# A change to a kernel

A Trainium2 kernel in raw Bass. Each change is traced through the code before it is run; then its result is given, and at the end why.

## The inputs

From the reference program:

~~~python
kernel_name = 'mk_conv_seq_d2_conv_nchw128_r2_a7c1d2'
~~~

The reference program's inputs, by name, type and shape:

~~~text
x: float32 [4, 64, 32, 32]
L0_conv_norm_w: float32 [64]
L0_conv_norm_b: float32 [64]
L0_conv_Wq: float32 [64, 64]
L0_conv_bq: float32 [64]
L0_conv_Wk: float32 [64, 64]
L0_conv_bk: float32 [64]
L0_conv_Wv: float32 [64, 64]
L0_conv_bv: float32 [64]
L0_conv_Wo: float32 [64, 64]
L0_conv_bo: float32 [64]
L1_conv_gamma: float32 [64]
L1_conv_beta: float32 [64]
L1_conv_wq: float32 [64, 64]
L1_conv_bq: float32 [64]
L1_conv_wk: float32 [64, 64]
L1_conv_bk: float32 [64]
L1_conv_wv: float32 [64, 64]
L1_conv_bv: float32 [64]
L1_conv_wo: float32 [64, 64]
L1_conv_bo: float32 [64]
~~~

## The kernel

This version passes the check below. Lines that stand in the diff are not repeated here, as marked.

~~~python
from contextlib import ExitStack
import concourse.bass as bass
from concourse import mybir
ALU = mybir.AluOpType
ACT = mybir.ActivationFunctionType
AX = mybir.AxisListType
F32 = mybir.dt.float32
F32R = mybir.dt.float32r
P = 128
C = P // 2
WA = WB = 0
WQ, WK = WA, WA + C
NORM_W, NORM_B, BIAS_QK = P, P + 1, P + 2
VAL_T = P + 3
OUT_W = VAL_T + P
BIAS_O, BIAS_V = OUT_W + P, OUT_W + P + 1
LAYER_COLS = OUT_W + P + 2
# ... lines 18 to 35 stand in the diff
        def psum(name, shape):
            return ctx.enter_context(nc.psum_tensor(name, shape, F32))
        def sem(name):
            return ctx.enter_context(nc.semaphore(name))
        xs = sb("xs", [P, (LAYERS + 1) * B * HALF])
        layer = [sb(f"layer{n}", [P, LAYER_COLS]) for n in range(LAYERS)]
        wvo = [sb(f"wvo{n}", [P, P]) for n in range(LAYERS)]
        out_const = [sb(f"out_const{n}", [P, 1]) for n in range(LAYERS)]
# ... lines 44 to 69 stand in the diff
        attn = [sb(f"attn{b}", [P, HALF]) for b in range(2)]
        den = sb("den", [P, HALF])
        rden = sb("rden", [P, HALF])
        ps_scores = [psum(f"ps_scores{b}", [P, N]) for b in range(2)]
        ps_max = psum("ps_max", [P, N])
        ps_attn = psum("ps_attn", [P, HALF])
        ps_misc = psum("ps_misc", [P, HALF])
        x_in = [sem(f"x_in{b}") for b in range(B)]
        params_in = [sem(f"params_in{n}") for n in range(LAYERS)]
        consts_in = sem("consts_in")
        ones_set = sem("ones_set")
        half_set = sem("half_set")
# ... lines 82 to 114 stand in the diff
        den_copied = sem("den_copied")
        attn_copied = sem("attn_copied")
        rden_done = sem("rden_done")
# ... lines 118 to 155 stand in the diff
            def store(image, parts):
                unit = UNITS - B + image
                for part in range(parts):
                    sp.wait_ge(final_done, unit + 1 + part)
                    cols = slice(part * HALF // parts, (part + 1) * HALF // parts)
# ... lines 161 to 173 stand in the diff
                    store(w - 1 - B, 1)
            store(B - 1, CHUNKS)
            sp.wait_ge(stored, 16 * (B - 1 + CHUNKS))
        @block.gpsimd
        def _(pool):
            pool.memset(ones[:, :], 1.0).then_inc(ones_set, 1)
# ... lines 180 to 207 stand in the diff
                pool.wait_ge(attn_copied, u + 1)
                for c in range(CHUNKS):
                    cols = chunk(c)
                    pool.wait_ge(rden_done, CHUNKS * u + c + 1)
                    pool.tensor_tensor(a[:, cols], a[:, cols], rden[:, cols], ALU.mult).then_inc(normed, 1)
                    pool.wait_ge(normed, u + c + 1)
                    pool.tensor_tensor(xs[:, at + cols.start:at + cols.stop], a[:, cols],
                                       xs[:, u * HALF + cols.start:u * HALF + cols.stop],
# ... lines 216 to 240 stand in the diff
                    act.activation(bias_q[n][rows, :], layer[n][0:C, BIAS_QK:BIAS_QK + 1], ACT.Copy)
# ... lines 242 to 260 stand in the diff
            def bias_x(u):
                act.wait_ge(setup_done, u // B + 1)
# ... lines 263 to 270 stand in the diff
            def exp(u, t):
# ... lines 272 to 278 stand in the diff
                if u:
                    act.wait_ge(rden_done, CHUNKS * u)
                act.activation(den[:, :], ps_misc[:, :], ACT.Copy).then_inc(den_copied, 1)
# ... lines 282 to 310 stand in the diff
                    copy_v(w + 2)
                exp(w, 4)
                exp(w, 5)
                if prep:
                    bias_x(w + 2)
                if w + 1 < UNITS:
                    stage_max(w + 1)
                exp(w, 6)
                exp(w, 7)
# ... lines 320 to 375 stand in the diff
                dve.wait_ge(wvo_zero, n + 1)
                for half in range(2):
                    rows = slice(half * C, half * C + C)
                    dve.tensor_copy(wvo[n][rows, half * C:half * C + C], ps_attn[rows, 0:C])
                dve.tensor_scalar(out_const[n][:, :], ps_attn[:, C:C + 1],
                                  layer[n][:, BIAS_O:BIAS_O + 1], None, ALU.add).then_inc(setup_done, 1)
            def add_late(t):
                dve.wait_ge(exp_done, TILES * LAST + t + 1)
                if t == EARLY + 1:
                    dve.wait_ge(den_mm, LAST)
                    first = probs[EARLY]
                else:
# ... lines 388 to 464 stand in the diff
            dve.wait_ge(normed, LAST)
            dve.wait_ge(den_mm, UNITS)
            for c in range(CHUNKS):
                dve.reciprocal(rden[:, chunk(c)], ps_misc[:, chunk(c)]).then_inc(rden_done, 1)
        @block.tensor
        def _(pe):
# ... lines 471 to 487 stand in the diff
                pe.matmul(k[first, :], p[second, WK:WK + C], h[second, :], start=True, stop=True).then_inc(proj_mm, 1)
            def project_v(u):
                for j in range(JS):
# ... lines 491 to 513 stand in the diff
                ps = ps_scores[t % 2]
# ... lines 515 to 529 stand in the diff
                if t == 0:
                    pe.wait_ge(v_copied, u + 1)
                    if u:
                        pe.wait_ge(attn_copied, u)
                pe.wait_ge(exp_done, TILES * u + t + 1)
                n, j = divmod(t, JS)
                v = vals[u % RING][:, j * P + n * C:j * P + n * C + C]
                for half, cols in enumerate(halves()):
                    mm = pe.matmul(ps_attn[half * C:(half + 1) * C, :], v, probs[t][:, cols],
# ... lines 539 to 545 stand in the diff
                mm.then_inc(den_mm, 1)
# ... lines 547 to 553 stand in the diff
                    pe.wait_ge(exp_done, TILES * UNITS)
                summed = (prob_sum[LAST % 2], LATE, probs[TILES - 1])[part]
                for half, cols in enumerate(halves()):
                    mm = pe.matmul(ps_misc[half * C:(half + 1) * C, :], ones[:, :], summed[:, cols],
                                   start=(part == 0), stop=(part == 2))
                if part == 2:
                    mm.then_inc(den_mm, 1)
            def setup(n):
                p = layer[n]
                pe.wait_ge(params_in[n], 16)
                pe.matmul(ps_attn[:, 0:C], p[0:C, VAL_T:VAL_T + P], p[0:C, OUT_W:OUT_W + C], start=True, stop=True)
                pe.matmul(ps_attn[:, C:C + 1], p[0:C, OUT_W:OUT_W + P], p[0:C, BIAS_V:BIAS_V + 1],
# ... lines 566 to 639 stand in the diff
                    if w:
                        pe.wait_ge(den_copied, w)
                    project_v(w + 2)
                values(w, 0)
# ... lines 644 to 651 stand in the diff
                values(w, 2)
                values(w, 3)
                if nxt:
                    if prep:
                        pe.wait_ge(v_copied, w + 3)
                    elif w:
                        pe.wait_ge(den_copied, w)
                    turn_max(w + 1)
                next_max(8)
                scores(w, 6)
                scores(w, 7)
                next_max(9)
                values(w, 4)
                values(w, 5)
            denominators_last(0)
            values(LAST, 6)
            denominators_last(1)
            denominators_last(2)
            values(LAST, 7)
def pack_layer(np, wq, wk, bq, bk, v_rows, o_cols, bv, bo, norm_w, norm_b):
    C = wq.shape[0]
    p = np.zeros((P, LAYER_COLS), wq.dtype)
    for half, at in enumerate((WA, WB)):
        rows = slice(half * C, half * C + C)
        p[rows, at:at + C] = wq
        p[rows, at + C:at + P] = wk
        p[rows, NORM_W] = norm_w
        p[rows, NORM_B] = norm_b
        p[rows, BIAS_QK] = (bq, bk)[half]
        p[rows, BIAS_O] = bo
        p[0:C, VAL_T + half * C:VAL_T + half * C + C] = v_rows
        p[0:C, OUT_W + half * C:OUT_W + half * C + C] = o_cols
    p[0:C, BIAS_V] = bv
    return p
def kernel(**inputs):
    import numpy as np
    import concourse.bacc as bacc
    from concourse.bass_utils import run_bass_kernel_spmd
    a = {k: np.asarray(v) for k, v in inputs.items()}
    x = a["x"]
    B, C, H, W = x.shape
    half = H * W // 2
    xh = np.ascontiguousarray(x.reshape(B, C, 2, half).transpose(0, 2, 1, 3).reshape(B, 2 * C, half))
    g0 = lambda n: a["L0_conv_" + n]
    g1 = lambda n: a["L1_conv_" + n]
    layers = np.stack([
        pack_layer(np, g0("Wq"), g0("Wk"), g0("bq"), g0("bk"), g0("Wv").T, g0("Wo"), g0("bv"), g0("bo"),
                   g0("norm_w"), g0("norm_b")),
        pack_layer(np, g1("wq").T, g1("wk").T, g1("bq"), g1("bk"), g1("wv"), g1("wo").T, g1("bv"), g1("bo"),
                   g1("gamma"), g1("beta")),
    ])
    per_group = C // 32
    group = np.arange(P) % C // per_group
    consts = np.concatenate([np.eye(P), (group[:, None] == group[None, :]) / (4 * per_group)], 1).astype(np.float32)
    nc = bacc.Bacc("TRN2", target_bir_lowering=False, num_devices=1)
    arrays = {"x_dram": xh, "layers_dram": layers, "consts_dram": consts}
    aps = [nc.dram_tensor(k, v.shape, F32, kind="ExternalInput").ap() for k, v in arrays.items()]
    out = nc.dram_tensor("out_dram", xh.shape, F32, kind="ExternalOutput").ap()
    attention_pair(nc, *aps, out)
    r = run_bass_kernel_spmd(nc, [arrays], core_ids=[0])
    got = r.results[0]["out_dram"]
    return got.reshape(B, 2, C, half).transpose(0, 2, 1, 3).reshape(B, C, H, W)
~~~

## The check

Each version is built for the chip and then run in the instruction-level simulator with its race detector on. The run must end, and the outputs must be finite and agree with the reference within bounds. A version can fail by a data race, a semaphore race, a deadlock, NaN or inf, wrong values, a read of memory that it has not written, or a refusal by the build. The simulator fills memory that was never written with NaN and refuses most reads of bytes that still belong to an earlier tile. The race detector takes semaphore waits and drains, with what follows from them, as order. Queue order serves between TensorE's matmuls and transposes, except in the row-tile case below; on another engine it does not order a compute instruction's write after an earlier compute instruction's read, whatever the distance. It also counts as data races, when nothing orders them, two engines on one PSUM bank and 32-partition quadrant, reads included; two matmuls from different row tiles of one tiling mode into one bank and quadrant; and two Pool instructions in which different Q7 cores both read or both write the same 16 partitions, the cores being counted from each operand's start partition. A wait on an engine's compute instruction covers its earlier compute instructions. Most reads of SBUF or PSUM bytes last written under another tensor's name are refused, padding included.

## Change 1, to the kernel above

~~~diff
--- before.py
+++ after.py
@@ -18,18 +18,17 @@
 EPS = (1e-5, 1e-6)
 LAYERS = 2
 RING = 3
-LEAD = 2
-EARLY = 4
 CHUNKS = 4
+NEIGHBOUR = [lane ^ 1 for lane in range(32)]
 def attention_pair(nc, x, layer_params, consts, out):
     B, _, HALF = x.shape
     N = 2 * HALF
     TILES = N // P
     UNITS = LAYERS * B
-    ADDS = TILES - 1
+    LAST = UNITS - 1
     SCALE = float(C) ** -0.5
     JS = HALF // P
-    GN = 7
+    POOL_ADDS = TILES - 2
     with ExitStack() as ctx:
         def sb(name, shape, dt=F32):
             return ctx.enter_context(nc.sbuf_tensor(name, shape, dt))
@@ -44,26 +43,29 @@
         bias_q = [sb(f"bias_q{n}", [P, 1]) for n in range(LAYERS)]
         bias_k = [sb(f"bias_k{n}", [P, 1]) for n in range(LAYERS)]
         const_sb = sb("const_sb", [P, 2 * P])
-        ident, half_group_mean = const_sb[:, 0:P], const_sb[:, P:2 * P]
+        ident = const_sb[:, 0:P]
         ones = sb("ones", [P, C])
         ones_r = sb("ones_r", [P, P], F32R)
         minus_half = sb("minus_half", [P, 1])
-        stats6 = sb("stats6", [P, 6])
-        own = sb("own", [P, 2])
+        warm = sb("warm", [P, 1])
+        stats = sb("stats", [P, 24])
+        moments = sb("moments", [P, 2])
         neg_mean = sb("neg_mean", [P, 1])
-        dev = sb("dev", [P, 1])
-        var_about = sb("var_about", [P, 1])
         var_eps = sb("var_eps", [P, 1])
         rstd = sb("rstd", [P, 1])
-        gain = sb("gain", [P, 1])
-        shift = sb("shift", [P, 1])
+        gain = sb("gain", [P, UNITS])
+        shift = sb("shift", [P, UNITS])
         h = sb("h", [P, HALF])
-        q_hi = [sb(f"q_hi{b}", [P, N], F32R) for b in range(RING)]
+        q_hi = [sb(f"q_hi{b}", [P, HALF], F32R) for b in range(RING)]
         q_lo = [sb(f"q_lo{b}", [P, HALF], F32R) for b in range(RING)]
         keys = [sb(f"keys{b}", [P, 2 * N], F32R) for b in range(RING)]
+        full_q = sb("full_q", [P, HALF])
+        full_k = sb("full_k", [P, HALF])
         q_row = [sb(f"q_row{b}", [P, HALF], F32R) for b in range(2)]
         vals = [sb(f"vals{b}", [P, HALF]) for b in range(RING)]
-        neg_max = [sb(f"neg_max{b}", [P, TILES]) for b in range(2)]
+        part_max = [sb(f"part_max{b}", [P, 2 * TILES]) for b in range(2)]
+        neg_max = sb("neg_max", [P, TILES])
+        max_cols = sb("max_cols", [P, TILES * C])
         max_rows = sb("max_rows", [TILES, P], F32R)
         probs = [sb(f"probs{t}", [P, N]) for t in range(TILES)]
         prob_sum = [sb(f"prob_sum{b}", [P, N]) for b in range(2)]
@@ -82,33 +84,41 @@
         ones_r_set = sem("ones_r_set")
         wvo_zero = sem("wvo_zero")
         rows_zero = sem("rows_zero")
+        cols_zero = sem("cols_zero")
         biases_set = sem("biases_set")
         setup_mm = sem("setup_mm")
         setup_done = sem("setup_done")
-        gn_step = sem("gn_step")
-        mean_mm = sem("mean_mm")
-        var_mm = sem("var_mm")
+        stat_step = sem("stat_step")
         var_ready = sem("var_ready")
         rstd_ready = sem("rstd_ready")
+        gain_ready = sem("gain_ready")
+        affine_ready = sem("affine_ready")
         h_ready = sem("h_ready")
         proj_mm = sem("proj_mm")
         q_hi_done = sem("q_hi_done")
         k_hi_done = sem("k_hi_done")
+        q_full = sem("q_full")
+        k_full = sem("k_full")
         q_lo_done = sem("q_lo_done")
         k_lo_done = sem("k_lo_done")
+        first_k_hi = sem("first_k_hi")
+        first_q_lo = sem("first_q_lo")
+        first_k_lo = sem("first_k_lo")
         v_mm = sem("v_mm")
         v_copied = sem("v_copied")
         x_biased = sem("x_biased")
-        q_swapped = [sem(f"q_swapped{b}") for b in range(RING)]
-        k_swapped = [sem(f"k_swapped{b}") for b in range(RING)]
+        hi_swapped = [sem(f"hi_swapped{b}") for b in range(RING)]
+        lo_swapped = [sem(f"lo_swapped{b}") for b in range(RING)]
         max_mm = sem("max_mm")
         max_done = sem("max_done")
+        max_joined = sem("max_joined")
         max_turned = sem("max_turned")
         max_staged = sem("max_staged")
         row_in = [sem(f"row_in{b}") for b in range(2)]
         scores_mm = sem("scores_mm")
         exp_done = sem("exp_done")
         pv_mm = sem("pv_mm")
+        first_added = sem("first_added")
         added = sem("added")
         late_added = sem("late_added")
         den_mm = sem("den_mm")
@@ -118,38 +128,39 @@
         normed = sem("normed")
         final_done = sem("final_done")
         stored = sem("stored")
-        LAST = UNITS - 1
-        LATE = prob_sum[(LAST + 1) % 2]
         def slot(unit):
             return slice(unit * HALF, (unit + 1) * HALF)
         def chunk(c):
             return slice(c * HALF // CHUNKS, (c + 1) * HALF // CHUNKS)
         def halves():
             return (slice(0, HALF), slice(HALF, N))
-        def last_swap(unit):
+        def ring_count(unit):
             return 32 * (unit // RING + 1)
         def last_row(unit):
-            return 32 * (unit // 2 + 1)
+            return 32 * (unit // 2) if unit % 2 == 0 else 32 * (unit // 2 + 1)
+        HI, LO = slice(0, HALF), slice(HALF, N)
+        HI_X, LO_X = slice(N, N + HALF), slice(N + HALF, 2 * N)
+        LATE = prob_sum[(LAST + 1) % 2]
+        EARLY = 4
         block = ctx.enter_context(nc.Block())
         @block.sync
         def _(sp):
             for b in range(B):
                 sp.dma_start(xs[:, slot(b)], x[b]).then_inc(x_in[b], 16)
-            def swap_q(u):
-                t = q_hi[u % RING]
-                sp.wait_ge(q_hi_done, u + 1)
-                sp.dma_start(t[0:C, HALF:N].bitcast(F32), t[C:P, 0:HALF].bitcast(F32)).then_inc(q_swapped[u % RING], 16)
-                sp.dma_start(t[C:P, HALF:N].bitcast(F32), t[0:C, 0:HALF].bitcast(F32)).then_inc(q_swapped[u % RING], 16)
-            def swap_k(u):
+            def swap_hi(u):
                 t = keys[u % RING]
-                sp.wait_ge(k_hi_done, u + 1)
-                sp.wait_ge(k_lo_done, u + 1)
-                sp.dma_start(t[0:C, N:2 * N].bitcast(F32), t[C:P, 0:N].bitcast(F32)).then_inc(k_swapped[u % RING], 16)
-                sp.dma_start(t[C:P, N:2 * N].bitcast(F32), t[0:C, 0:N].bitcast(F32)).then_inc(k_swapped[u % RING], 16)
+                sp.wait_ge(k_hi_done if u else first_k_hi, u if u else 1)
+                sp.dma_start(t[0:C, HI_X].bitcast(F32), t[C:P, HI].bitcast(F32)).then_inc(hi_swapped[u % RING], 16)
+                sp.dma_start(t[C:P, HI_X].bitcast(F32), t[0:C, HI].bitcast(F32)).then_inc(hi_swapped[u % RING], 16)
+            def swap_lo(u):
+                t = keys[u % RING]
+                sp.wait_ge(k_lo_done if u else first_k_lo, u if u else 1)
+                sp.dma_start(t[0:C, LO_X].bitcast(F32), t[C:P, LO].bitcast(F32)).then_inc(lo_swapped[u % RING], 16)
+                sp.dma_start(t[C:P, LO_X].bitcast(F32), t[0:C, LO].bitcast(F32)).then_inc(lo_swapped[u % RING], 16)
             def place_rows(u):
                 sp.wait_ge(max_staged, u + 1)
-                if u < 2:
-                    sp.wait_ge(rows_zero, u + 1)
+                if u == 1:
+                    sp.wait_ge(rows_zero, 1)
                 for n in range(2):
                     row = q_row[u % 2][n * C:n * C + 1, :].bitcast(F32).rearrange("p (t n) -> p t n", t=JS)
                     sp.dma_start(row, max_rows[n * JS:(n + 1) * JS, :].bitcast(F32)).then_inc(row_in[u % 2], 16)
@@ -161,13 +172,12 @@
                     at = (unit + B) * HALF
                     sp.dma_start(out[image, :, cols], xs[:, at + cols.start:at + cols.stop]).then_inc(stored, 16)
             for u in range(2):
-                swap_q(u)
-                swap_k(u)
-            place_rows(0)
+                swap_hi(u)
+                swap_lo(u)
             for w in range(UNITS):
                 if w + 2 < UNITS:
-                    swap_q(w + 2)
-                    swap_k(w + 2)
+                    swap_hi(w + 2)
+                    swap_lo(w + 2)
                 if w + 1 < UNITS:
                     place_rows(w + 1)
                 if w > B:
@@ -180,28 +190,35 @@
             pool.memset(minus_half[:, :], -0.5).then_inc(half_set, 1)
             for n in range(LAYERS):
                 pool.memset(wvo[n][:, :], 0.0).then_inc(wvo_zero, 1)
+            pool.memset(max_cols[:, :], 0.0).then_inc(cols_zero, 1)
             pool.memset(ones_r[:, :].bitcast(F32), 1.0).then_inc(ones_r_set, 1)
             def root(u):
                 pool.wait_ge(var_ready, u + 1)
+                if u:
+                    pool.wait_ge(gain_ready, u)
                 pool.tensor_tensor(rstd[:, :], var_eps[:, :], minus_half[:, :], ALU.pow).then_inc(rstd_ready, 1)
+            def low_parts_first():
+                pool.wait_ge(q_hi_done, 1)
+                pool.wait_ge(q_full, 1)
+                pool.tensor_tensor(q_lo[0][:, :], full_q[:, :], q_hi[0][:, :].bitcast(F32),
+                                   ALU.subtract).then_inc(first_q_lo, 1)
+                pool.wait_ge(first_k_hi, 1)
+                pool.wait_ge(k_full, 1)
+                pool.tensor_tensor(keys[0][:, LO], full_k[:, :], keys[0][:, HI].bitcast(F32),
+                                   ALU.subtract).then_inc(first_k_lo, 1)
             def add(u, t):
                 pool.wait_ge(exp_done, TILES * u + t + 1)
-                if t == 1:
-                    if u >= 2:
-                        pool.wait_ge(den_mm, u - 1)
-                    first = probs[0]
+                if t == 2:
+                    pool.wait_ge(first_added, u + 1)
                 else:
-                    pool.wait_ge(added, ADDS * u + t - 1)
-                    first = prob_sum[u % 2]
-                pool.tensor_tensor(prob_sum[u % 2][:, :], first[:, :], probs[t][:, :], ALU.add).then_inc(added, 1)
+                    pool.wait_ge(added, POOL_ADDS * u + t - 2)
+                total = prob_sum[u % 2]
+                pool.tensor_tensor(total[:, :], total[:, :], probs[t][:, :], ALU.add).then_inc(added, 1)
             def finish(u):
-                pool.wait_ge(rden_done, CHUNKS * (u + 1))
-                pool.wait_ge(attn_copied, u + 1)
-                a = attn[u % 2]
-                pool.tensor_tensor(a[:, :], a[:, :], rden[:, :], ALU.mult).then_inc(normed, 1)
                 pool.wait_ge(normed, u + 1)
                 pool.wait_ge(x_biased, u + 1)
-                pool.tensor_tensor(xs[:, slot(u + B)], a[:, :], xs[:, slot(u)], ALU.add).then_inc(final_done, 1)
+                pool.tensor_tensor(xs[:, slot(u + B)], attn[u % 2][:, :], xs[:, slot(u)],
+                                   ALU.add).then_inc(final_done, 1)
             def finish_last(u):
                 a = attn[u % 2]
                 at = (u + B) * HALF
@@ -216,25 +233,29 @@
                                        ALU.add).then_inc(final_done, 1)
             pool.wait_ge(half_set, 1)
             root(0)
-            for b in range(2):
-                pool.memset(q_row[b][:, :].bitcast(F32), 0.0).then_inc(rows_zero, 1)
+            pool.memset(q_row[1][:, :].bitcast(F32), 0.0).then_inc(rows_zero, 1)
             root(1)
+            low_parts_first()
+            for u in range(2, B):
+                root(u)
             for w in range(UNITS):
-                if w + 2 < UNITS:
-                    root(w + 2)
-                for t in range(1, TILES if w < LAST else EARLY):
-                    if t == 6 and w:
+                for t in range(2, TILES if w < LAST else EARLY):
+                    add(w, t)
+                    if t == 4 and w:
                         finish(w - 1)
-                    add(w, t)
                 if w == LAST:
                     finish(w - 1)
+                if B <= w + 3 < UNITS:
+                    root(w + 3)
             pool.wait_ge(x_biased, UNITS)
             finish_last(LAST)
         @block.scalar
         def _(act):
+            act.wait_ge(half_set, 1)
+            act.activation(warm[:, :], minus_half[:, :], ACT.Exp)
+            act.dma_start(layer[0][:, :], layer_params[0]).then_inc(params_in[0], 16)
             act.dma_start(const_sb[:, :], consts).then_inc(consts_in, 16)
-            for n in range(LAYERS):
-                act.dma_start(layer[n][:, :], layer_params[n]).then_inc(params_in[n], 16)
+            act.dma_start(layer[1][:, :], layer_params[1]).then_inc(params_in[1], 16)
             def spread_biases(n):
                 act.wait_ge(params_in[n], 16)
                 for rows in (slice(0, C), slice(C, P)):
@@ -242,19 +263,26 @@
                     mm = act.activation(bias_k[n][rows, :], layer[n][C:P, BIAS_QK:BIAS_QK + 1], ACT.Copy)
                 mm.then_inc(biases_set, 1)
             def apply_norm(u):
-                act.wait_ge(gn_step, GN * u + 7)
+                act.wait_ge(affine_ready, u + 1)
                 if u:
                     act.wait_ge(v_mm, u)
-                act.activation(h[:, :], xs[:, slot(u)], ACT.Identity, bias=shift[:, :],
-                               scale=gain[:, :]).then_inc(h_ready, 1)
+                act.activation(h[:, :], xs[:, slot(u)], ACT.Identity, bias=shift[:, u:u + 1],
+                               scale=gain[:, u:u + 1]).then_inc(h_ready, 1)
             def high_q(u):
                 act.wait_ge(biases_set, u // B + 1)
                 act.wait_ge(proj_mm, u + 1)
-                act.activation(q_hi[u % RING][:, 0:HALF], ps_scores[0][:, 0:HALF], ACT.Identity,
+                act.activation(q_hi[u % RING][:, :], ps_scores[0][:, HI], ACT.Identity,
                                bias=bias_q[u // B][:, :]).then_inc(q_hi_done, 1)
             def high_k(u):
-                act.activation(keys[u % RING][:, 0:HALF], ps_scores[0][:, HALF:N], ACT.Identity,
+                act.activation(keys[u % RING][:, HI], ps_scores[0][:, LO], ACT.Identity,
                                bias=bias_k[u // B][:, :]).then_inc(k_hi_done, 1)
+            def whole_q(u):
+                act.activation(full_q[:, :], ps_scores[0][:, HI], ACT.Identity,
+                               bias=bias_q[u // B][:, :]).then_inc(q_full, 1)
+            def whole_k(u):
+                act.wait_ge(first_k_hi, 1)
+                act.activation(full_k[:, :], ps_scores[0][:, LO], ACT.Identity,
+                               bias=bias_k[u // B][:, :]).then_inc(k_full, 1)
             def copy_v(u):
                 act.wait_ge(v_mm, u + 1)
                 act.activation(vals[u % RING][:, :], ps_misc[:, :], ACT.Copy).then_inc(v_copied, 1)
@@ -263,8 +291,11 @@
                 act.wait_ge(h_ready, u + 1)
                 act.activation(xs[:, slot(u)], xs[:, slot(u)], ACT.Identity,
                                bias=out_const[u // B][:, :]).then_inc(x_biased, 1)
+            def stage_first(u):
+                act.wait_ge(max_turned, u + 1)
+                act.activation(q_row[u % 2][:, :], ps_misc[:, :], ACT.Copy).then_inc(max_staged, 1)
             def stage_max(u):
-                if u:
+                if u > 1:
                     act.wait_ge(row_in[(u - 1) % 2], last_row(u - 1))
                 act.wait_ge(max_turned, u + 1)
                 act.activation(max_rows[:, :], ps_misc[0:TILES, 0:P], ACT.Copy).then_inc(max_staged, 1)
@@ -272,7 +303,10 @@
                 act.wait_ge(scores_mm, TILES * u + t + 1)
                 if u:
                     act.wait_ge(pv_mm, TILES * (u - 1) + t + 1)
-                    act.wait_ge(added, ADDS * (u - 1) + max(t, 1))
+                    if t < 2:
+                        act.wait_ge(first_added, u)
+                    else:
+                        act.wait_ge(added, POOL_ADDS * (u - 1) + t - 1)
                 act.activation(probs[t][:, :], ps_scores[t % 2][:, :], ACT.Exp, scale=SCALE).then_inc(exp_done, 1)
             def copy_den(u):
                 act.wait_ge(den_mm, u + 1)
@@ -282,29 +316,34 @@
             def copy_attn(u):
                 act.wait_ge(pv_mm, TILES * (u + 1))
                 if u >= 2:
-                    act.wait_ge(normed, u - 1)
+                    act.wait_ge(final_done, u - 1)
                 act.activation(attn[u % 2][:, :], ps_attn[:, :], ACT.Copy).then_inc(attn_copied, 1)
             spread_biases(0)
-            for u in range(2):
-                apply_norm(u)
-                high_q(u)
-                high_k(u)
-                copy_v(u)
-                bias_x(u)
-                if u == 0:
-                    spread_biases(1)
-            stage_max(0)
+            apply_norm(0)
+            high_q(0)
+            whole_q(0)
+            whole_k(0)
+            copy_v(0)
+            apply_norm(1)
+            bias_x(0)
+            spread_biases(1)
+            high_q(1)
+            high_k(1)
+            copy_v(1)
+            bias_x(1)
+            stage_first(0)
             for w in range(UNITS):
                 prep = w + 2 < UNITS
                 exp(w, 0)
                 exp(w, 1)
                 if w:
                     copy_attn(w - 1)
-                    copy_den(w - 1)
                 if prep:
                     apply_norm(w + 2)
                 exp(w, 2)
                 exp(w, 3)
+                if w:
+                    copy_den(w - 1)
                 if prep:
                     high_q(w + 2)
                     high_k(w + 2)
@@ -320,56 +359,83 @@
             copy_attn(LAST)
         @block.vector
         def _(dve):
-            def gn_own(u):
-                base = GN * u
-                dve.bn_stats(stats6[:, :], xs[:, slot(u)]).then_inc(gn_step, 1)
-                dve.wait_ge(gn_step, base + 1)
-                dve.bn_aggr(own[:, :], stats6[:, :]).then_inc(gn_step, 1)
-            def gn_about(u):
-                base = GN * u
-                dve.wait_ge(mean_mm, u + 1)
-                dve.tensor_scalar(neg_mean[:, :], ps_misc[:, 0:1], -2.0, None, ALU.mult).then_inc(gn_step, 1)
-                dve.tensor_scalar(dev[:, :], ps_misc[:, 0:1], -2.0, own[:, 0:1],
-                                  ALU.mult, ALU.add).then_inc(gn_step, 1)
-                dve.wait_ge(gn_step, base + 4)
-                dve.tensor_scalar(var_about[:, :], dev[:, :], dev[:, :], own[:, 1:2],
-                                  ALU.mult, ALU.add).then_inc(gn_step, 1)
-            def gn_var(u):
-                dve.wait_ge(var_mm, u + 1)
-                dve.tensor_scalar(var_eps[:, :], ps_misc[:, 1:2], 2.0, EPS[u // B],
-                                  ALU.mult, ALU.add).then_inc(var_ready, 1)
-            def gn_affine(u):
-                base = GN * u
+            STEPS = 6
+            def own_stats(u):
+                if u >= B:
+                    dve.wait_ge(final_done, u - B + 1)
+                else:
+                    dve.wait_ge(x_in[u], 16)
+                dve.bn_stats(stats[:, 0:6], xs[:, slot(u)]).then_inc(stat_step, 1)
+            def group_stats(u):
+                base = STEPS * u
+                dve.wait_ge(stat_step, base + 1)
+                dve.stream_shuffle(stats[:, 6:12], stats[:, 0:6], NEIGHBOUR).then_inc(stat_step, 1)
+                dve.wait_ge(stat_step, base + 2)
+                dve.tensor_copy(stats[0:C, 12:24], stats[C:P, 0:12]).then_inc(stat_step, 1)
+                dve.tensor_copy(stats[C:P, 12:24], stats[0:C, 0:12]).then_inc(stat_step, 1)
+                dve.wait_ge(stat_step, base + 4)
+                dve.bn_aggr(moments[:, :], stats[:, :]).then_inc(stat_step, 1)
+                dve.wait_ge(stat_step, base + 5)
+                if u:
+                    dve.wait_ge(rstd_ready, u)
+                dve.tensor_scalar(var_eps[:, :], moments[:, 1:2], EPS[u // B], None, ALU.add).then_inc(var_ready, 1)
+                dve.tensor_scalar(neg_mean[:, :], moments[:, 0:1], -1.0, None, ALU.mult).then_inc(stat_step, 1)
+            def affine(u):
+                base = STEPS * u
                 p = layer[u // B]
+                dve.wait_ge(params_in[u // B], 16)
                 dve.wait_ge(rstd_ready, u + 1)
-                if u:
-                    dve.wait_ge(h_ready, u)
-                dve.tensor_scalar(gain[:, :], rstd[:, :], p[:, NORM_W:NORM_W + 1], None, ALU.mult).then_inc(gn_step, 1)
-                dve.wait_ge(gn_step, base + 6)
-                dve.tensor_scalar(shift[:, :], neg_mean[:, :], gain[:, :], p[:, NORM_B:NORM_B + 1],
-                                  ALU.mult, ALU.add).then_inc(gn_step, 1)
+                dve.tensor_scalar(gain[:, u:u + 1], rstd[:, :], p[:, NORM_W:NORM_W + 1], None,
+                                  ALU.mult).then_inc(gain_ready, 1)
+                dve.wait_ge(gain_ready, u + 1)
+                dve.wait_ge(stat_step, base + 6)
+                dve.tensor_scalar(shift[:, u:u + 1], neg_mean[:, :], gain[:, u:u + 1], p[:, NORM_B:NORM_B + 1],
+                                  ALU.mult, ALU.add).then_inc(affine_ready, 1)
+            def high_k_first(u):
+                dve.wait_ge(biases_set, 1)
+                dve.wait_ge(proj_mm, u + 1)
+                dve.tensor_scalar(keys[u % RING][:, HI], ps_scores[0][:, LO], bias_k[u // B][:, :], None,
+                                  ALU.add).then_inc(first_k_hi, 1)
             def low_q(u):
                 dve.wait_ge(q_hi_done, u + 1)
-                dve.scalar_tensor_tensor(out=q_lo[u % RING][:, :], in0=ps_scores[0][:, 0:HALF],
-                                         scalar=bias_q[u // B][:, :],
-                                         in1=q_hi[u % RING][:, 0:HALF].bitcast(F32),
+                dve.scalar_tensor_tensor(out=q_lo[u % RING][:, :], in0=ps_scores[0][:, HI],
+                                         scalar=bias_q[u // B][:, :], in1=q_hi[u % RING][:, :].bitcast(F32),
                                          op0=ALU.add, op1=ALU.subtract).then_inc(q_lo_done, 1)
             def low_k(u):
-                dve.wait_ge(k_hi_done, u + 1)
-                dve.scalar_tensor_tensor(out=keys[u % RING][:, HALF:N], in0=ps_scores[0][:, HALF:N],
-                                         scalar=bias_k[u // B][:, :],
-                                         in1=keys[u % RING][:, 0:HALF].bitcast(F32),
+                dve.wait_ge(k_hi_done, u)
+                dve.scalar_tensor_tensor(out=keys[u % RING][:, LO], in0=ps_scores[0][:, LO],
+                                         scalar=bias_k[u // B][:, :], in1=keys[u % RING][:, HI].bitcast(F32),
                                          op0=ALU.add, op1=ALU.subtract).then_inc(k_lo_done, 1)
-            def row_max(u, t, ps=ps_max):
-                dve.wait_ge(max_mm, TILES * u + t + 1)
-                dve.tensor_reduce(neg_max[u % 2][:, t:t + 1], ps[:, :], AX.X, ALU.max,
+            def part(u, m, ps=ps_max):
+                crossed, j = divmod(m, JS)
+                at = 2 * j + crossed
+                dve.wait_ge(max_mm, TILES * u + m + 1)
+                dve.tensor_reduce(part_max[u % 2][:, at:at + 2 * JS + 1:2 * JS],
+                                  ps[:, :].rearrange("p (g n) -> p g n", g=2), AX.X, ALU.max,
                                   negate=True).then_inc(max_done, 1)
+            def join(u, joined):
+                dve.wait_ge(max_done, TILES * (u + 1))
+                if u > 1:
+                    dve.wait_ge(max_turned, u)
+                dve.tensor_reduce(joined, part_max[u % 2][:, :].rearrange("p (t s) -> p t s", s=2),
+                                  AX.X, ALU.min).then_inc(max_joined, 1)
+            def first_add(u):
+                dve.wait_ge(exp_done, TILES * u + 2)
+                if u >= 2:
+                    dve.wait_ge(den_mm, u - 1)
+                dve.tensor_tensor(prob_sum[u % 2][:, :], probs[0][:, :], probs[1][:, :],
+                                  ALU.add).then_inc(first_added, 1)
             def reciprocal(u, c):
                 if c == 0:
                     dve.wait_ge(den_copied, u + 1)
                     if u:
                         dve.wait_ge(normed, u)
                 dve.reciprocal(rden[:, chunk(c)], den[:, chunk(c)]).then_inc(rden_done, 1)
+            def normalise(u):
+                dve.wait_ge(rden_done, CHUNKS * (u + 1))
+                dve.wait_ge(attn_copied, u + 1)
+                a = attn[u % 2]
+                dve.tensor_tensor(a[:, :], a[:, :], rden[:, :], ALU.mult).then_inc(normed, 1)
             def setup(n):
                 dve.wait_ge(setup_mm, n + 1)
                 dve.wait_ge(params_in[n], 16)
@@ -388,77 +454,69 @@
                     dve.wait_ge(late_added, t - EARLY - 1)
                     first = LATE
                 dve.tensor_tensor(LATE[:, :], first[:, :], probs[t][:, :], ALU.add).then_inc(late_added, 1)
-            dve.wait_ge(x_in[0], 16)
-            gn_own(0)
-            gn_about(0)
-            gn_var(0)
-            dve.wait_ge(params_in[0], 16)
-            gn_affine(0)
+            own_stats(0)
+            group_stats(0)
+            affine(0)
             setup(0)
-            dve.wait_ge(x_in[1], 16)
-            gn_own(1)
-            low_q(0)
-            low_k(0)
-            row_max(0, 0, ps_max)
-            gn_about(1)
-            row_max(0, 1, ps_scores[1])
-            gn_var(1)
-            row_max(0, 2, ps_max)
-            dve.wait_ge(params_in[1], 16)
-            gn_affine(1)
-            row_max(0, 3, ps_scores[1])
-            row_max(0, 4, ps_max)
+            own_stats(1)
+            group_stats(1)
+            high_k_first(0)
+            affine(1)
+            part(0, 0, ps_max)
+            part(0, 1, ps_scores[1])
+            part(0, 2, ps_max)
+            part(0, 3, ps_scores[1])
+            part(0, 4, ps_max)
+            part(0, 5, ps_scores[1])
+            part(0, 6, ps_max)
+            part(0, 7, ps_scores[1])
+            dve.wait_ge(cols_zero, 1)
+            join(0, max_cols[:, ::C])
+            low_q(1)
+            low_k(1)
+            part(1, 0, ps_max)
             setup(1)
-            row_max(0, 5, ps_scores[1])
-            low_q(1)
-            row_max(0, 6, ps_max)
-            low_k(1)
-            row_max(0, 7, ps_scores[1])
-            dve.wait_ge(x_in[2], 16)
-            gn_own(2)
-            row_max(1, 0, ps_max)
-            row_max(1, 1, ps_scores[1])
-            for b in range(3, B):
-                dve.wait_ge(x_in[b], 16)
+            part(1, 1, ps_scores[1])
+            for u in range(2, B):
+                own_stats(u)
+                group_stats(u)
+                affine(u)
             for w in range(UNITS):
                 prep = w + 2 < UNITS
                 nxt = w + 1 < UNITS
                 if nxt:
-                    row_max(w + 1, 2)
-                if prep:
-                    gn_about(w + 2)
+                    part(w + 1, 2)
+                    part(w + 1, 3)
+                first_add(w)
                 if nxt:
-                    row_max(w + 1, 3)
-                if prep:
-                    gn_var(w + 2)
-                    gn_affine(w + 2)
-                if nxt:
-                    row_max(w + 1, 4)
+                    part(w + 1, 4)
                 if w:
                     reciprocal(w - 1, 0)
                 if nxt:
-                    row_max(w + 1, 5)
+                    part(w + 1, 5)
                 if prep:
                     low_q(w + 2)
                     low_k(w + 2)
                 if w:
                     reciprocal(w - 1, 1)
                 if nxt:
-                    row_max(w + 1, 6)
+                    part(w + 1, 6)
                 if w:
                     reciprocal(w - 1, 2)
                 if nxt:
-                    row_max(w + 1, 7)
+                    part(w + 1, 7)
+                    join(w + 1, neg_max[:, :])
                 if w:
                     reciprocal(w - 1, 3)
+                    normalise(w - 1)
                 if prep:
-                    row_max(w + 2, 0)
-                if w + 3 < UNITS:
-                    if w + 3 >= B:
-                        dve.wait_ge(final_done, w + 3 - B + 1)
-                    gn_own(w + 3)
+                    part(w + 2, 0)
+                if B <= w + 3 < UNITS:
+                    own_stats(w + 3)
+                    group_stats(w + 3)
+                    affine(w + 3)
                 if prep:
-                    row_max(w + 2, 1)
+                    part(w + 2, 1)
                 if w == LAST:
                     for t in range(EARLY + 1, TILES - 1):
                         add_late(t)
@@ -471,17 +529,11 @@
             def keep_warm(times, ps=ps_scores[1]):
                 for _ in range(times):
                     pe.matmul(ps[0:C, 0:C], ones[:, :], ones[:, :], start=True, stop=True)
-            def group_mean_of(u):
-                pe.wait_ge(gn_step, GN * u + 2)
-                pe.matmul(ps_misc[:, 0:1], half_group_mean, own[:, 0:1], start=True, stop=True).then_inc(mean_mm, 1)
-            def group_var_of(u):
-                pe.wait_ge(gn_step, GN * u + 5)
-                pe.matmul(ps_misc[:, 1:2], half_group_mean, var_about[:, :], start=True, stop=True).then_inc(var_mm, 1)
             def project(u):
                 p = layer[u // B]
                 pe.wait_ge(h_ready, u + 1)
                 first, second = slice(0, C), slice(C, P)
-                q, k = ps_scores[0][:, 0:HALF], ps_scores[0][:, HALF:N]
+                q, k = ps_scores[0][:, HI], ps_scores[0][:, LO]
                 pe.matmul(q[first, :], p[first, WQ:WQ + C], h[first, :], start=True, stop=True)
                 pe.matmul(q[second, :], p[second, WQ:WQ + C], h[second, :], start=True, stop=True)
                 pe.matmul(k[second, :], p[first, WK:WK + C], h[first, :], start=True, stop=True)
@@ -491,23 +543,34 @@
                     cols = slice(j * P, (j + 1) * P)
                     mm = pe.matmul(ps_misc[:, cols], h[:, cols], wvo[u // B][:, :], start=True, stop=True)
                 mm.then_inc(v_mm, 1)
-            def max_scores(u, t, ps=ps_max):
-                n, j = divmod(t, JS)
+            def partial_max(u, m, ps=ps_max):
+                crossed, j = divmod(m, JS)
                 q, k = q_hi[u % RING], keys[u % RING]
-                if t == 0:
-                    pe.wait_ge(q_swapped[u % RING], last_swap(u))
-                    pe.wait_ge(k_hi_done, u + 1)
-                a, b = n * HALF + j * P, (1 - n) * HALF + j * P
-                pe.matmul(ps[:, 0:HALF], q[0:C, a:a + P], k[0:C, 0:HALF], start=True, stop=True)
-                pe.matmul(ps[:, HALF:N], q[C:P, b:b + P], k[C:P, 0:HALF], start=True, stop=True).then_inc(max_mm, 1)
+                if m == 0:
+                    pe.wait_ge(q_hi_done, u + 1)
+                    pe.wait_ge(k_hi_done if u else first_k_hi, u if u else 1)
+                if m == JS:
+                    pe.wait_ge(hi_swapped[u % RING], ring_count(u))
+                tile, side = slice(j * P, (j + 1) * P), HI_X if crossed else HI
+                pe.matmul(ps[:, HI], q[0:C, tile], k[0:C, side], start=True, stop=True)
+                pe.matmul(ps[:, LO], q[C:P, tile], k[C:P, side], start=True, stop=True).then_inc(max_mm, 1)
+            def turn_first(u):
+                pe.wait_ge(max_joined, u + 1)
+                for j in range(JS):
+                    cols = slice(j * P, (j + 1) * P)
+                    for n in range(2):
+                        at = (n * JS + j) * C
+                        mm = pe.matmul(ps_misc[n * C:(n + 1) * C, cols], max_cols[:, at:at + C], ident,
+                                       start=True, stop=True)
+                mm.then_inc(max_turned, 1)
             def turn_max(u):
-                pe.wait_ge(max_done, TILES * (u + 1))
-                pe.transpose(ps_misc[0:TILES, 0:P], neg_max[u % 2][:, :], ident).then_inc(max_turned, 1)
+                pe.wait_ge(max_joined, u + 1)
+                pe.transpose(ps_misc[0:TILES, 0:P], neg_max[:, :], ident).then_inc(max_turned, 1)
             def scores(u, t):
                 q, ql, k, row = q_hi[u % RING], q_lo[u % RING], keys[u % RING], q_row[u % 2]
                 if t == 0:
-                    pe.wait_ge(k_swapped[u % RING], last_swap(u))
-                    pe.wait_ge(q_lo_done, u + 1)
+                    pe.wait_ge(lo_swapped[u % RING], ring_count(u))
+                    pe.wait_ge(q_lo_done if u else first_q_lo, u if u else 1)
                 g = TILES * u + t
                 if g >= 2:
                     pe.wait_ge(exp_done, g - 1)
@@ -515,15 +578,18 @@
                 n, j = divmod(t, JS)
                 a, b = (1 - n) * N + j * P, n * N + j * P
                 top, low = slice(0, C), slice(C, P)
-                left, right = ps[:, 0:HALF], ps[:, HALF:N]
-                pe.matmul(left, k[top, a:a + P], q[top, 0:HALF], start=True, stop=False)
-                pe.matmul(right, k[low, b:b + P], q[low, 0:HALF], start=True, stop=False)
+                left, right = ps[:, HI], ps[:, LO]
+                pe.matmul(left, k[top, a:a + P], q[top, :], start=True, stop=False)
+                pe.matmul(right, k[low, b:b + P], q[low, :], start=True, stop=False)
                 pe.matmul(left, k[top, a:a + P], ql[top, :], start=False, stop=False)
                 pe.matmul(right, k[low, b:b + P], ql[low, :], start=False, stop=False)
-                pe.matmul(left, k[top, a + HALF:a + HALF + P], q[top, 0:HALF], start=False, stop=False)
-                pe.matmul(right, k[low, b + HALF:b + HALF + P], q[low, 0:HALF], start=False, stop=False)
+                pe.matmul(left, k[top, a + HALF:a + HALF + P], q[top, :], start=False, stop=False)
+                pe.matmul(right, k[low, b + HALF:b + HALF + P], q[low, :], start=False, stop=False)
                 if t == 0:
-                    pe.wait_ge(row_in[u % 2], last_row(u))
+                    if u:
+                        pe.wait_ge(row_in[u % 2], last_row(u))
+                    else:
+                        pe.wait_ge(max_staged, 1)
                 pe.matmul(left, ones_r[top, :], row[top, :], start=False, stop=True)
                 pe.matmul(right, ones_r[low, :], row[low, :], start=False, stop=True).then_inc(scores_mm, 1)
             def values(u, t):
@@ -539,7 +605,7 @@
                                    start=(t == 0), stop=(t == TILES - 1))
                 mm.then_inc(pv_mm, 1)
             def denominators(u):
-                pe.wait_ge(added, ADDS * (u + 1))
+                pe.wait_ge(added, POOL_ADDS * (u + 1))
                 for half, cols in enumerate(halves()):
                     mm = pe.matmul(ps_misc[half * C:(half + 1) * C, :], ones[:, :], prob_sum[u % 2][:, cols],
                                    start=True, stop=True)
@@ -547,7 +613,7 @@
             def denominators_last(part):
                 if part == 0:
                     pe.wait_ge(den_copied, LAST)
-                    pe.wait_ge(added, ADDS * LAST + EARLY - 1)
+                    pe.wait_ge(added, POOL_ADDS * LAST + EARLY - 2)
                 elif part == 1:
                     pe.wait_ge(late_added, TILES - EARLY - 2)
                 else:
@@ -566,74 +632,63 @@
                           start=True, stop=True).then_inc(setup_mm, 1)
             pe.wait_ge(ones_set, 1)
             keep_warm(20)
-            pe.wait_ge(consts_in, 16)
-            group_mean_of(0)
             setup(0)
-            group_var_of(0)
             keep_warm(16)
             project(0)
             pe.wait_ge(setup_done, 1)
             project_v(0)
+            partial_max(0, 0, ps_max)
+            partial_max(0, 1, ps_scores[1])
+            for m in range(2, 5):
+                pe.wait_ge(max_done, m - 1)
+                partial_max(0, m, (ps_max, ps_scores[1])[m % 2])
+            pe.wait_ge(q_full, 1)
+            pe.wait_ge(k_full, 1)
+            project(1)
             pe.wait_ge(v_copied, 1)
-            keep_warm(16)
-            group_mean_of(1)
-            max_scores(0, 0, ps_max)
-            max_scores(0, 1, ps_scores[1])
-            group_var_of(1)
-            for t in range(2, 5):
-                pe.wait_ge(max_done, t - 1)
-                max_scores(0, t, (ps_max, ps_scores[1])[t % 2])
+            project_v(1)
             setup(1)
+            for m in range(5, TILES):
+                pe.wait_ge(max_done, m - 1)
+                partial_max(0, m, (ps_max, ps_scores[1])[m % 2])
+            pe.wait_ge(consts_in, 16)
+            pe.wait_ge(v_copied, 2)
+            pe.wait_ge(max_done, TILES - 1)
+            partial_max(1, 0, ps_max)
+            turn_first(0)
+            pe.wait_ge(max_done, TILES)
+            partial_max(1, 1, ps_scores[1])
+            pe.wait_ge(ones_r_set, 1)
             pe.wait_ge(q_lo_done, 1)
             pe.wait_ge(k_lo_done, 1)
-            project(1)
-            pe.wait_ge(max_done, 4)
-            max_scores(0, 5, ps_scores[1])
-            project_v(1)
-            for t in range(6, TILES):
-                pe.wait_ge(max_done, t - 1)
-                max_scores(0, t, (ps_max, ps_scores[1])[t % 2])
-            pe.wait_ge(v_copied, 2)
-            turn_max(0)
-            pe.wait_ge(ones_r_set, 1)
-            pe.wait_ge(max_done, TILES)
-            max_scores(1, 0, ps_max)
-            max_scores(1, 1, ps_scores[1])
-            pe.wait_ge(q_lo_done, 2)
-            pe.wait_ge(k_lo_done, 2)
             for w in range(UNITS):
                 prep = w + 2 < UNITS
                 nxt = w + 1 < UNITS
                 def next_max(m):
                     if m < TILES and nxt:
                         pe.wait_ge(max_done, TILES * (w + 1) + m)
-                        max_scores(w + 1, m)
+                        partial_max(w + 1, m)
                     elif m >= TILES and prep:
                         pe.wait_ge(max_done, TILES * (w + 2) + m - TILES)
-                        max_scores(w + 2, m - TILES)
-                next_max(2)
-                if prep:
-                    pe.wait_ge(max_staged, w + 1)
-                    group_mean_of(w + 2)
+                        partial_max(w + 2, m - TILES)
+                if w:
+                    next_max(2)
                 scores(w, 0)
                 if w == 0:
                     pe.wait_ge(max_done, TILES + 2)
+                    next_max(2)
                 scores(w, 1)
-                if prep:
-                    group_var_of(w + 2)
                 next_max(3)
                 if w:
                     values(w - 1, 6)
                     values(w - 1, 7)
-                    if prep:
-                        pe.wait_ge(var_ready, w + 3)
-                    else:
-                        pe.wait_ge(max_staged, min(w + 1, UNITS))
-                    denominators(w - 1)
                 next_max(4)
                 scores(w, 2)
                 scores(w, 3)
                 next_max(5)
+                if w:
+                    pe.wait_ge(max_staged, min(w + 1, UNITS))
+                    denominators(w - 1)
                 if prep:
                     pe.wait_ge(exp_done, TILES * w + 3)
                     project(w + 2)
@@ -644,8 +699,8 @@
                 values(w, 1)
                 next_max(6)
                 if prep:
-                    pe.wait_ge(q_lo_done, w + 3)
-                    pe.wait_ge(k_lo_done, w + 3)
+                    pe.wait_ge(q_lo_done, w + 2)
+                    pe.wait_ge(k_lo_done, w + 2)
                 scores(w, 4)
                 scores(w, 5)
                 next_max(7)
~~~

### Trace

**Step 1. Hunks in order.**
- Constants: `LEAD`, `GN` and `ADDS` go; `NEIGHBOUR` and `POOL_ADDS = TILES - 2` come.
- Buffers: `q_hi` shrinks to HALF; `full_q`, `full_k`, `stats`, `moments`, `part_max`, `max_cols` and `warm` arrive; `neg_max` becomes single; `gain` and `shift` get a column per unit.
- Semaphores: `gn_step`, `mean_mm` and `var_mm` are replaced; `first_*`, `max_joined`, `hi_swapped` and `lo_swapped` are new.
- SP: K swaps split into high and low; no Q swap; `place_rows` starts at unit 1.
- Pool: `low_parts_first`, six adds per unit, shorter `finish`, moved roots.
- Act: `whole_q`, `whole_k`, `stage_first`; `copy_den` moves after `exp(w, 3)`.
- DVE: group norm without matmuls, `part`/`join`, `first_add`, `normalise`.
- PE: `partial_max`, `turn_first`, new prelude and waits.

**Step 2. Shapes and banks.** TILES is 8 from the exps, so N=1024, HALF=512, JS=4. Each `ps_scores` and `ps_max` takes two banks, `ps_attn` and `ps_misc` one each: 8 banks. HI and LO of `ps_scores[0]` are therefore different banks. `UNITS = 2B`.

**Step 3. Group statistics.** `stat_step` per unit: bn_stats 1, shuffle 2, copies 3 and 4, aggr 5, neg_mean 6, matching `STEPS = 6`. A group is two channels in each half; lane^1 plus the copy across 64 partitions gives four records of 6, hence 24 columns with equal counts. Does `neg_mean` of unit 1 overwrite a pending read by `shift` of unit 0? Queue order on DVE gives nothing, but `dve.wait_ge(stat_step, base + 1)` waits on the bn_stats issued after that `shift`, and such a wait covers earlier instructions. The same covers `moments` and `stats`. `var_eps` waits `rstd_ready, u`, and `rstd` waits `gain_ready, u`.

**Step 4. First unit's high and low parts.** After `proj_mm` 1, Act reads the HI bank (`high_q`, `whole_q`) while DVE reads LO (`high_k_first`). Can the two meet in a bank? `whole_k` reads LO only after `act.wait_ge(first_k_hi, 1)`, so no. Pool reads only SBUF: `full_q` after `q_full`, `keys[0]` HI after `first_k_hi`, `full_k` after `k_full`. `project(1)` overwrites both banks after `q_full` and `k_full`; these stand behind all four readers.

**Step 5. Shifted counts.** `k_hi_done` starts with `high_k(1)`, so unit u reaches u; `low_k` waits u, SP waits u, PE waits u. `q_hi_done` still counts every unit, u+1. `q_lo_done` and `k_lo_done` reach u at unit u; the loop waits w+2 for unit w+2. `scores(0, 0)` uses `first_q_lo` 1 and `lo_swapped[0]` 32. Counts agree.

**Step 6. Maxima.** `part(u, m)` writes columns at and at+8 with at=2j+crossed: m=0 gives 0, 8; m=7 gives 7, 15; slice end 16 fits. Column pairs (t s) then hold both key halves for query tile t. Values are negated, so `ALU.min` gives minus the maximum. In `partial_max` the row tile 0 matmul goes to the HI bank and row tile 64 to LO; no shared bank.
Does `part(w + 2, 0)` overwrite `part_max` before `join(w)` has read it? `partial_max(w + 2, 0)` waited `max_done` 8(w+2), an increment by `part(w + 1, 7)`, issued after `join(w)`; `max_mm` brings that order to DVE. `join` on `neg_max` waits `max_turned, u`, the turn of u-1.

**Step 7. First row.** Join 0 writes `max_cols[:, ::C]`, 8 columns of 512, after `cols_zero`. `turn_first` then multiplies [128, 64] slices by `ident` into partitions n*64; only row n*C is nonzero, the rest zeros. `stage_first` copies all of it into `q_row[0]`, so no memset of that buffer is missed. `place_rows(2)` later rewrites those two rows; `last_row(2)`=32, `last_row(1)`=32, `last_row(3)`=64, equal to the DMA totals. `stage_max(1)` needs no row wait, being the first write of `max_rows`.

**Step 8. `ps_misc` turns.** The removed block held `pe.wait_ge(max_staged, w + 1)` at w=0. What now keeps `project_v(2)` from overwriting what `stage_first` reads? `scores(0, 0)` has `pe.wait_ge(max_staged, 1)` before it in PE order. For w=1: `denominators(0)` waits `max_staged` 2, `project_v(3)` waits `den_copied` 1, `turn_max(2)` waits `v_copied` 4. At LAST, `denominators(LAST - 1)` waits `max_staged` UNITS, and part 0 waits `den_copied` LAST.

**Step 9. `ps_attn` in the prelude.** DVE `setup(1)` now reads it between `part(1, 0)` and `part(1, 1)`. `values(0, 0)` overwrites it; PE has waited `max_done` 10, i.e. `part(1, 1)`, which covers the earlier read. `scores(0, 1)` on `ps_scores[1]` rests on the same wait.

**Step 10. Sums.** `first_add` makes probs 0+1; Pool adds t=2..7, `added` 6u+t-1. `exp(u, t)` waits 6(u-1)+t-1, or `first_added, u` for t<2. `denominators` waits 6(u+1). At LAST Pool adds t=2, 3: 6·LAST+2 = `POOL_ADDS * LAST + EARLY - 2`. Late adds are t=5, 6: two, as waited. Reuse of `prob_sum` waits `den_mm, u - 1`, itself behind the adds.

**Step 11. Finish.** `normalise` on DVE waits `rden_done` 4(u+1) and `attn_copied`. `copy_attn(u)` waits `final_done, u - 1`, i.e. `finish(u - 2)`. `normed` gets Pool increments at LAST only after `rden_done` beyond 4·LAST, which DVE issues after `normed` reached LAST; no wait is met by unordered increments of the two engines.

**Step 12. Cycles.** Take w=1 with B=4. DVE `own_stats(4)` waits `final_done` 1, so Pool needs `exp(1, 4)` and `normalise(0)`. `normalise(0)` is earlier on DVE. `scores(1, 4)` needs `q_lo_done` 3 from `low_q(3)`, also earlier. `part(2, 7)` before `normalise(0)` needs `next_max(7)`, which comes after `scores(1, 5)`, needing `exp(1, 3)`. `reciprocal(0, 0)` needs `copy_den(0)`, after `exp(1, 3)`, and PE `denominators(0)`, after `next_max(5)`; that needs `part(2, 4)`, earlier on DVE. No loop. Prelude: `root(2)` stands after `low_parts_first`, whose Act and DVE sources do not need it. With B=3 w=0 would block, but the passing code waits the same `final_done` there, so B is at least 4.

**Step 13. Operands.** `high_k_first` and Pool's subtraction write F32R tensors from fp32, as matmul inputs; readers bitcast the same tensor. DVE inputs start at partition 0 together. Q7 cores see one start partition throughout. SBUF: `q_hi` frees 6 KiB, `full_*` and `max_cols` take 6; growth is small. The Trainium skill gives `STREAM_SHUFFLE` as a DVE operation, but not its builder's argument form.

**Step 14. Weighing.** No fault was found. The riskiest new access is `project_v(2)` over `ps_misc` while `stage_first` may read it, closed by `pe.wait_ge(max_staged, 1)` in `scores(0, 0)`. What remains is a possible refusal over `stream_shuffle` or a strided output. The forecast is a pass.

Verdict before the run: it passes the check (chance of passing: 83 in 100).

### Result

The version passed the check.

## Why change 1 passed

A near version failed with a semaphore race:

~~~text
SemaphoreRace: DVE (I-841) increments semaphore 128:k_lo_done from 1 to 2 and is not ordered after SP (I-60)'s wait for it >= 1, which can be met by Pool (I-161) (incremented it to 1) and also by this update: on hardware the wait may pass after either.
~~~

From that version to this one (the hunks that bear on the fault; 5 others are left out):

~~~diff
--- before.py
+++ after.py
@@ -102,4 +102,7 @@
         q_lo_done = sem("q_lo_done")
         k_lo_done = sem("k_lo_done")
+        first_k_hi = sem("first_k_hi")
+        first_q_lo = sem("first_q_lo")
+        first_k_lo = sem("first_k_lo")
         v_mm = sem("v_mm")
         v_copied = sem("v_copied")
@@ -147,10 +150,10 @@
             def swap_hi(u):
                 t = keys[u % RING]
-                sp.wait_ge(k_hi_done, u + 1)
+                sp.wait_ge(k_hi_done if u else first_k_hi, u if u else 1)
                 sp.dma_start(t[0:C, HI_X].bitcast(F32), t[C:P, HI].bitcast(F32)).then_inc(hi_swapped[u % RING], 16)
                 sp.dma_start(t[C:P, HI_X].bitcast(F32), t[0:C, HI].bitcast(F32)).then_inc(hi_swapped[u % RING], 16)
             def swap_lo(u):
                 t = keys[u % RING]
-                sp.wait_ge(k_lo_done, u + 1)
+                sp.wait_ge(k_lo_done if u else first_k_lo, u if u else 1)
                 sp.dma_start(t[0:C, LO_X].bitcast(F32), t[C:P, LO].bitcast(F32)).then_inc(lo_swapped[u % RING], 16)
                 sp.dma_start(t[C:P, LO_X].bitcast(F32), t[0:C, LO].bitcast(F32)).then_inc(lo_swapped[u % RING], 16)
@@ -195,13 +198,13 @@
                     pool.wait_ge(gain_ready, u)
                 pool.tensor_tensor(rstd[:, :], var_eps[:, :], minus_half[:, :], ALU.pow).then_inc(rstd_ready, 1)
-            def low_parts(u):
-                pool.wait_ge(q_full, u + 1)
-                pool.wait_ge(q_hi_done, u + 1)
-                pool.tensor_tensor(q_lo[u % RING][:, :], full_q[:, :], q_hi[u % RING][:, :].bitcast(F32),
-                                   ALU.subtract).then_inc(q_lo_done, 1)
-                pool.wait_ge(k_full, u + 1)
-                pool.wait_ge(k_hi_done, u + 1)
-                pool.tensor_tensor(keys[u % RING][:, LO], full_k[:, :], keys[u % RING][:, HI].bitcast(F32),
-                                   ALU.subtract).then_inc(k_lo_done, 1)
+            def low_parts_first():
+                pool.wait_ge(q_hi_done, 1)
+                pool.wait_ge(q_full, 1)
+                pool.tensor_tensor(q_lo[0][:, :], full_q[:, :], q_hi[0][:, :].bitcast(F32),
+                                   ALU.subtract).then_inc(first_q_lo, 1)
+                pool.wait_ge(first_k_hi, 1)
+                pool.wait_ge(k_full, 1)
+                pool.tensor_tensor(keys[0][:, LO], full_k[:, :], keys[0][:, HI].bitcast(F32),
+                                   ALU.subtract).then_inc(first_k_lo, 1)
             def add(u, t):
                 pool.wait_ge(exp_done, TILES * u + t + 1)
@@ -401,5 +403,5 @@
                                          op0=ALU.add, op1=ALU.subtract).then_inc(q_lo_done, 1)
             def low_k(u):
-                dve.wait_ge(k_hi_done, u + 1)
+                dve.wait_ge(k_hi_done, u)
                 dve.scalar_tensor_tensor(out=keys[u % RING][:, LO], in0=ps_scores[0][:, LO],
                                          scalar=bias_k[u // B][:, :], in1=keys[u % RING][:, HI].bitcast(F32),
@@ -569,5 +571,5 @@
                 if t == 0:
                     pe.wait_ge(lo_swapped[u % RING], ring_count(u))
-                    pe.wait_ge(q_lo_done, u + 1)
+                    pe.wait_ge(q_lo_done if u else first_q_lo, u if u else 1)
                 g = TILES * u + t
                 if g >= 2:
@@ -658,6 +660,6 @@
             partial_max(1, 1, ps_scores[1])
             pe.wait_ge(ones_r_set, 1)
-            pe.wait_ge(q_lo_done, 2)
-            pe.wait_ge(k_lo_done, 2)
+            pe.wait_ge(q_lo_done, 1)
+            pe.wait_ge(k_lo_done, 1)
             for w in range(UNITS):
                 prep = w + 2 < UNITS
@@ -698,6 +700,6 @@
                 next_max(6)
                 if prep:
-                    pe.wait_ge(q_lo_done, w + 3)
-                    pe.wait_ge(k_lo_done, w + 3)
+                    pe.wait_ge(q_lo_done, w + 2)
+                    pe.wait_ge(k_lo_done, w + 2)
                 scores(w, 4)
                 scores(w, 5)
~~~

The place most open to fault is unit 0's low key part, which Pool now makes while DVE's `low_k` makes every later unit's. The rule comes from the message: a wait must not be one that different, unordered increments can meet.

In the near version Pool's `low_parts(0)` and DVE's `low_k(1)` both raised `k_lo_done`, and SP's `swap_lo(0)` waited for it to reach 1. The message names these three. Both producers run on after `k_full`: Pool subtracts straight away, and DVE goes on through `project(1)` and `high_k(1)`. No printed line put DVE's increment after SP's wait or after Pool's increment. Had DVE come first, SP could have copied `keys[0]` LO before Pool wrote it (not run).

This version gives the first unit its own semaphore: `pool.tensor_tensor(keys[0][:, LO], ...).then_inc(first_k_lo, 1)` is its only increment, and SP waits with `sp.wait_ge(k_lo_done if u else first_k_lo, u if u else 1)`. `k_lo_done` is then raised by DVE alone, one per unit from unit 1, so PE's waits drop to 1 in the prelude and `w + 2` in the loop. `first_q_lo` separates the low query part in the same way; the message does not name that pair.

On a chip. No chip run of this version is shown, and a pass in the simulator leaves that open.

The trace in hindsight. The forecast was right. Steps 4 and 5 decided it, tracing the new semaphores' producers and counts, but they never asked whether one semaphore could be met by two engines; only step 11 asked that, of `normed`.

Step 3 is false in "The same covers `moments` and `stats`": the next unit's `bn_stats` overwrites `stats[:, 0:6]` before that wait; the previous unit's `dve.wait_ge(stat_step, base + 5)` covers it.

Step 13 is false in "DVE inputs start at partition 0 together": `stats[C:P, 0:12]` starts at partition 64, as the copy's only tensor input.

The pass settles step 14's doubts about `stream_shuffle` and the strided output for the build and simulator.

To carry over. When a change moves one unit's work to another engine, check for each semaphore it raises whether another engine's increment could meet the same wait unordered, besides recounting the thresholds.
